# A change to a kernel

A Trainium2 kernel in raw Bass for eight cores. Each change is traced through the code before it is run; then its result is given, and at the end why.

## The inputs

From the reference program:

~~~python
kernel_name = 'mk_adj_preln_d2_adj_r2_b9fc50'
~~~

The reference program's inputs, by name, type and shape, before any split over the cores:

~~~text
x: float32 [8, 1024, 128]
adj: float32 [8, 1024, 1024]
L0_gnn_fc_w: float32 [128, 1024]
L0_gnn_fc_b: float32 [1024]
L0_gnn_q_w: float32 [128, 1]
L0_gnn_q_b: float32 [1]
L0_gnn_k_w: float32 [128, 1]
L0_gnn_k_b: float32 [1]
L0_gnn_fp_w: float32 [1024, 128]
L0_gnn_fp_b: float32 [128]
L1_gnn_w_se: float32 [3, 128]
L1_gnn_b_se: float32 [3]
L1_gnn_conv1_w: float32 [128, 128, 1]
L1_gnn_bn1_g: float32 [128]
L1_gnn_bn1_b: float32 [128]
L1_gnn_bn1_m: float32 [128]
L1_gnn_bn1_v: float32 [128]
L1_gnn_conv2_w: float32 [128, 128, 17]
L1_gnn_bn2_g: float32 [128]
L1_gnn_bn2_b: float32 [128]
L1_gnn_bn2_m: float32 [128]
L1_gnn_bn2_v: float32 [128]
L1_gnn_w_msg: float32 [128, 128]
L1_gnn_b_msg: float32 [128]
L1_gnn_w_ih: float32 [384, 256]
L1_gnn_b_ih: float32 [384]
L1_gnn_w_hh: float32 [384, 128]
L1_gnn_b_hh: float32 [384]
~~~

## The kernel

This version passes the check below. Parts that the changes do not touch are left out, as marked.

~~~python
import math
from contextlib import ExitStack
import numpy as np
import concourse.bass as bass
from concourse import mybir
F32 = mybir.dt.float32
F32R = mybir.dt.float32r
ALU = mybir.AluOpType
ACT = mybir.ActivationFunctionType
AX = mybir.AxisListType
CORES = 8
P = 128
N, D, H, S = 1024, 128, 8, 3
T = N // P
HALF = N // 2
# ... lines 16 to 24 left out
SLOPE = 0.01
HALF_C = math.exp(30.0)
HALF_SPAN = (1.0 - SLOPE) / 2
WARM_UP = (18, 4)
RING = 16
R_ROWS = 2
PARTS = ((0, 5), (5, T))
FIRST_PARTS = ((0, T // 2), (T // 2, T))
JOBS = [(0, *part) for part in FIRST_PARTS] + [(h, 0, T) for h in range(1, H - 2)] + [(h, *part) for part in PARTS for h in (H - 2, H - 1)]
# ... lines 34 to 53 left out
KQ = 2 * H
# ... lines 55 to 59 left out
def build(nc, x, adj_t_in, fc_t_in, fp_in, vecs_in, late_in, raw_in, out, r_dram):
    with ExitStack() as ctx:
        def sb(name, shape, dt=F32):
            return ctx.enter_context(nc.sbuf_tensor(name, shape, dt))
        def sem(name):
            return ctx.enter_context(nc.semaphore(name))
        with nc.sbuf_tensor("ring", [P, RING, N], F32) as ring, nc.sbuf_tensor("adj_t", [P, T, N], F32) as adj_t, \
                nc.sbuf_tensor("x_in", [P, T, D], F32) as x_in, nc.sbuf_tensor("h0", [P, T, D], F32) as h0:
# ... lines 68 to 72 left out
        kern_hi_tiles = sb("kern_hi_tiles", [P, T, N], F32R)
        msg_lo = sb("msg_lo", [P, T, D], F32R)
        msg_hi = sb("msg_hi", [P, T, D], F32R)
        h0_t = sb("h0_t", [P, N])
        x_conv_hi = sb("x_conv_hi", [P, N], F32R)
        with nc.sbuf_tensor("y", [P, T, D], F32) as y:
            pass
        pair_hi, pair_lo = sb("pair_hi", [P, PLANE], F32R), sb("pair_lo", [P, PLANE], F32R)
        with nc.sbuf_tensor("values0", [P, T, W], F32) as values0, nc.sbuf_tensor("values1", [P, T, W], F32) as values1:
# ... lines 82 to 84 left out
        with nc.sbuf_tensor("values2", [P, T, W], F32) as values2:
            pass
        dist_l = sb("dist_l", [P, T * W], F32R)[:, 0:N]
        values += [values2, sb("values3", [P, T, W])]
        with nc.sbuf_tensor("r_row0", [P, N], F32) as r_row0:
            pass
        feat = sb("feat", [P, P, T], F32R)
        with nc.sbuf_tensor("r_row1", [P, N], F32) as r_row1:
            pass
        dist_r = sb("dist_r", [P, N], F32R)
        r_row = [r_row0, r_row1]
        w_msg_dist, b_msg_dist = sb("w_msg_dist", [P, MSG_COLS]), sb("b_msg_dist", [P, MSG_COLS])
        b_dist_diag = sb("b_dist_diag", [P, S])
        kq_sb = sb("kq_sb", [P, T, 2 * H])
        k_low = sb("k_low", [P, T, H])
        r_col = sb("r_col", [P, H, T])
# ... lines 101 to 106 left out
        rden = sb("rden", [P, T])
        w_all = sb("w_all", [P, KQ + 2 * D])
        w_kq, w_val = w_all[:, 0:KQ], w_all[:, KQ:].rearrange("p (h d) -> p h d", h=2)
# ... lines 110 to 116 stand in the diff
        vecs = sb("vecs", [P, VEC_COLS])
        late = sb("late", [P, LATE_COLS])
        ones = sb("ones", [P, P])
# ... lines 120 to 123 left out
        with nc.sbuf_tensor("fc_t", [P, H, D], F32) as fc_t, nc.sbuf_tensor("fp", [P, H, D], F32) as fp:
# ... lines 125 to 135 left out
        x_conv_lo = sb("x_conv_lo", [P, N], F32R)
        h0_hi, h0_lo = (buf.rearrange("p e i -> p (e i)")[:, 0:N] for buf in (conv_hi, conv_lo))
        w_val_hi, w_val_lo = x_conv_hi[:, 0:(H - 2) * D], x_conv_lo[:, 0:(H - 2) * D]
        layer1 = sb("layer1", [P, 3, N])
# ... lines 140 to 144 left out
        kern = [ring[:, m, :] for m in range(T)]
        msg_dist = ring[:, 12:14, :].rearrange("p k n -> p (k n)")[:, 0:T * MSG_COLS].rearrange("p (t c) -> p t c", t=T)
        msg, coords = msg_dist[:, :, 0:D], msg_dist[:, :, D:MSG_COLS].rearrange("p t c -> p c t")
        sums_at = ring[:, 13, N - (S + 1) * T:N]
        squares, sq = sums_at[:, 0:S * T].rearrange("p (c t) -> p c t", c=S), sums_at[:, S * T:(S + 1) * T]
        tap_sum = h0_t.rearrange("p (k o) -> p k o", o=D)
# ... lines 151 to 154 left out
        conv_raw = ring[:, 9, :].rearrange("p (e i) -> p e i", e=2)
        h1_biased, x1_t = ring[:, 10, :].rearrange("p (f e i) -> p f e i", f=2, e=2), ring[:, 11, :]
        x1_blocks = ring[:, T - 1, :]
        x_conv, pair_raw = ring[:, 14, :], ring[:, 14, HALF:N]
        conv_part = ring[:, 13, QUARTER:QUARTER + HALF].rearrange("p (e i) -> p e i", e=2)
        r_gate, gh_half, z_gate = ring[:, 12, :], ring[:, 13, :], ring[:, 15, :]
        step, kept = ring[:, 0, :], ring[:, 1, :]
        out_t = ring[:, 2, :]
        ln = []
        for i in range(2):
            ln.append(dict(stats=sb(f"ln{i}_stats", [P, T, 6]), mv=sb(f"ln{i}_mv", [P, T, 2]),
                           var=sb(f"ln{i}_var", [P, T]), rstd=sb(f"ln{i}_rstd", [P, T]),
                           s_stats=sem(f"ln{i}_stats_ready"), s_mv=sem(f"ln{i}_moments_ready"),
                           s_var=sem(f"ln{i}_var_ready"), s_rstd=sem(f"ln{i}_rstd_ready"),
# ... lines 169 to 174 stand in the diff
        b_gate_in = vec("b_gate").rearrange("p (s g) -> p s g", s=2)
        b_dist, dist_scale, minus_lo = vec("b_dist"), vec("dist_scale"), vec("minus_lo")
        w_msg, conv1_w, w_dist, w_hh = (late[:, a:b] for a, b in (LATE["w_msg"], LATE["conv1"], LATE["w_dist"],
                                                                 LATE["w_hh"]))
        banks = ctx.enter_context(nc.psum_tensor("banks", [P, 8, HALF], F32))
        def bank_pair(i):
# ... lines 181 to 193 stand in the diff
        msg_banks = [banks[:, b, 0:3 * MSG_COLS].rearrange("p (k c) -> p k c", k=3) for b in (6, 7, 2)]
        sums_ps = [banks[:, b, :].rearrange("p (e i) -> p e i", e=2) for b in (3, 6)]
        odd_ps = [banks[:, b, 0:WIDE] for b in (0, 7)]
        dist_ps = [bank_pair(1), bank_pair(4)]
        nmp_ps = [banks[:, 3, :], banks[:, 0, :]]
        gate_h_ps, gate_r_ps = bank_pair(1), bank_pair(4)
        gate_n_ps = [banks[:, 0, :], banks[:, 3, :]]
        gate_z_pieces = [(slice(0, HALF), banks[:, 6, :]), (slice(HALF, HALF + QUARTER), banks[:, 7, 0:QUARTER]),
                         (slice(HALF + QUARTER, N), banks[:, 1, 0:QUARTER])]
        def first_values(t):
            return kqv_ps[:, t // 3, t % 3, KQ:]
        def o_block(j, i):
# ... lines 206 to 212 stand in the diff
        kq_sum_rep_ready, fp_acc_ready = sem("kq_sum_rep_ready"), sem("fp_acc_ready")
        ln_shift_ready = sem("ln_shift_ready")
        w_product, bout_product = sem("w_product"), sem("bout_product")
        kq_product, bias_product = sem("kq_product"), sem("bias_product")
        w_val_ready, w_kq_ready = sem("w_val_ready"), sem("w_kq_ready")
# ... lines 218 to 223 left out
        k_part_turned, k_max_ready, k_diag_ready = sem("k_part_turned"), sem("k_max_ready"), sem("k_diag_ready")
        k_max_spread, q_shift_ready = sem("k_max_spread"), sem("q_shift_ready")
        q_shifted, q_ready, k_low_ready = sem("q_shifted"), sem("q_ready"), sem("k_low_ready")
# ... lines 227 to 234 stand in the diff
        w_val_hi_ready, w_val_split = sem("w_val_hi_ready"), sem("w_val_split")
        tile_filled, tile_used = sem("tile_filled"), sem("tile_used")
        rden_ready, head_added, y_ready = sem("rden_ready"), sem("head_added"), sem("y_ready")
# ... lines 238 to 266 left out
        def block(buf, t):
            return buf[:, t * P:(t + 1) * P]
        def half(buf, i):
            return buf[:, i * HALF:(i + 1) * HALF]
        def tile_slot(j, t):
            return (T * j + t) % RING
        def token_columns(part):
            return slice(PARTS[part][0] * P, PARTS[part][1] * P)
        def pieces(part):
            a, b = PARTS[part][0] * P, PARTS[part][1] * P
            cuts = [a] + [c for c in (HALF,) if a < c < b] + [b]
            return [slice(c, d) for c, d in zip(cuts, cuts[1:])]
# ... lines 279 to 285 left out
        def load_x(eng, part):
            span = slice(*LN_PARTS[0][part])
            eng.dma_start(x_in[:, span, :], x[:, span, :]).then_inc(x_loaded[part], 16)
        @blk.sync
# ... lines 290 to 296 stand in the diff
                sp.dma_start(adj_t[:, 2 * i:2 * i + 2, :], adj_t_in[:, 2 * i:2 * i + 2, :]).then_inc(adj_loaded[i], 16)
            sp.wait_ge(r_stored, 16)
            for h in range(1, H):
                if h >= R_ROWS:
                    sp.wait_ge(tile_filled, T * JOB_OF_HEAD[h - R_ROWS + 1])
                sp.dma_start(r_row[h % R_ROWS][:, :], r_dram[h:h + 1, :].to_broadcast([P, N]))\
                  .then_inc(r_loaded[h % R_ROWS], 16)
                if h == R_ROWS - 1:
                    sp.dma_start(raw, raw_in).then_inc(raw_loaded, 16)
                    sp.dma_start(late[:, :], late_in).then_inc(late_loaded, 16)
            sp.wait_ge(x1_blocks_ready, 1)
            for q in range(P // BLOCK):
                for b in range(P // BLOCK):
                    src = x1_blocks[q * BLOCK:(q + 1) * BLOCK, :].rearrange("p (t d) -> p t d", t=T)
                    dst = x1_t[b * BLOCK:(b + 1) * BLOCK, :].rearrange("p (t n) -> p t n", t=T)
                    sp.dma_start(dst[:, :, q * BLOCK:(q + 1) * BLOCK], src[:, :, b * BLOCK:(b + 1) * BLOCK])\
                      .then_inc(x1_t_loaded, 16)
            for i, (cols, _) in enumerate(gate_z_pieces):
                sp.wait_ge(out_ready, i + 1)
                sp.dma_start(out[:, cols], out_t[:, cols]).then_inc(out_stored[i], 16)
            for i in range(len(gate_z_pieces)):
                sp.wait_ge(out_stored[i], 16)
        @blk.gpsimd
        def _(pool):
            pool.memset(ones[:, :], 1.0).then_inc(consts_ready, 1)
            pool.memset(minus_half[:, :], -0.5).then_inc(consts_ready, 1)
            def rstd(layer, part):
                s, span = ln[layer], slice(*LN_PARTS[layer][part])
                pool.wait_ge(s["s_mv"], part + 1)
                pool.tensor_scalar(s["var"][:, span], s["mv"][:, span, 1], EPS, None, ALU.add).then_inc(s["s_var"], 1)
                pool.wait_ge(s["s_var"], part + 1)
                pool.tensor_tensor(s["rstd"][:, span], s["var"][:, span], minus_half[:, span], ALU.pow)\
                    .then_inc(s["s_rstd"], 1)
# ... lines 330 to 337 stand in the diff
            pool.tensor_tensor(bn_tmp[:, :, 1], bn_tmp[:, :, 0], minus_half[:, 0:2], ALU.pow).then_inc(bn_step, 1)
            pool.wait_ge(late_loaded, 16)
            pool.tensor_copy(w_msg_dist[:, 0:D], w_msg)
            pool.tensor_copy(w_msg_dist[:, D:MSG_COLS], w_dist[:, 0:S]).then_inc(w_msg_dist_ready, 1)
            pool.wait_ge(values_ready, T * H)
            for buf in (conv_hi, conv_lo):
                for at in (0, PLANE - EDGE):
                    last = pool.tensor_scalar(buf[:, :, at:at + EDGE], ones[:, 0:2 * EDGE].rearrange("p (e i) -> p e i", e=2),
                                              0.0, None, ALU.mult)
            last.then_inc(pads_ready, 1)
            rstd(1, 0)
            rstd(1, 1)
        @blk.tensor
        def _(pe):
# ... lines 352 to 358 stand in the diff
                pe.wait_ge(h0_act_ready, part + 1)
                for t in range(*LN_PARTS[0][part]):
                    last = pe.transpose(block(slot_b, t), h0[:, t, :], ident)
# ... lines 362 to 364 left out
                pe.matmul(bias_ps, kq_sum_rep[:, :], vec("fcb"), start=True, stop=True).then_inc(bias_product, 1)
            def first_value_weights():
                pe.wait_ge(fp_loaded, 16)
# ... lines 368 to 385 stand in the diff
                pe.wait_ge(values_ready, T * (k + 2))
                pe.wait_ge(h0_split, 1)
                pe.wait_ge(w_val_split, 1)
                cols = slice(k // 2 * 2 * D, (k // 2 + 1) * 2 * D)
                for i in range(T // 2):
                    t = k % 2 * (T // 2) + i
                    slot = slot_b[:, i * 2 * D:(i + 1) * 2 * D]
                    pe.matmul(slot, block(h0_hi, t), w_val_hi[:, cols], start=True, stop=False)
# ... lines 394 to 405 stand in the diff
            score_bias()
            first_value_weights()
            turn_h0(1)
            pe.wait_ge(w_kq_ready, 1)
            pe.wait_ge(w_val_ready, 1)
            pe.wait_ge(b_sum_ready, 1)
            for t in range(T):
# ... lines 413 to 428 stand in the diff
                pe.matmul(rt_ps, r_col[:, :, :].rearrange("p h t -> p (h t)"), ident, start=True, stop=True)\
                  .then_inc(r_turned, 1)
            def output_bias():
                pe.wait_ge(fp_acc_ready, H)
                pe.wait_ge(vecs_loaded[1], 16)
                pe.wait_ge(values_ready, T * 5)
                pe.matmul(bout_ps, ones[:, :], fp_acc[:, :], start=True, stop=False)
                pe.matmul(bout_ps, ident, vec("fp_b"), start=False, stop=True)
                pe.wait_ge(b_diag_ready, 1)
                pe.matmul(b_coord_ps, ones[:, :], b_dist_diag[:, :], start=True, stop=True).then_inc(bout_product, 1)
            def turn_h1(part):
                pe.wait_ge(ln[1]["s_out"], part + 1)
                if part == 0:
                    pe.wait_ge(values_ready, T * H)
                a, b = PARTS[part]
                for t in range(a, b):
                    last = pe.transpose(block(h1_turn_ps[part], t - a), h1[:, t, :], ident)
# ... lines 446 to 451 stand in the diff
                    pe.wait_ge(values_ready, values_done(h, T - 1 if j == 1 else t))
                    pe.wait_ge(tile_filled, T * j + t + 1)
                    for work in side.get(t, ()):
                        work()
                    scores = ring[:, tile_slot(j, t), :]
                    for i in range(end - first):
                        last = pe.matmul(o_block(j, i), block(scores, first + i), values[h % 4][:, t, :],
                                         start=(t == 0 and i % 3 == 0), stop=(t == T - 1), skip_group_check=True)
                    last.then_inc(tile_used, 1)
# ... lines 461 to 470 stand in the diff
                    pair_values(h - 1)
                attend(j, {5: [output_bias]} if h == 3 else {T - 2: [lambda: turn_h1(0)]} if j == len(JOBS) - 1 else {})
            def project(ps, w, part, rows, done):
                for cols in pieces(part):
                    last = pe.matmul(ps[0:rows, cols], w, h1_t[:, cols], start=True, stop=True)
                last.then_inc(done, 1)
            def messages(part):
                pe.wait_ge(h1_t_ready, part + 1)
                for a, b, g in MSG_GROUPS[part]:
                    for t in range(a, b):
                        last = pe.matmul(msg_banks[g][:, t - a, :], block(h1_t, t), w_msg_dist[:, :], start=True, stop=True)
# ... lines 482 to 486 left out
            def turn_features(part):
# ... lines 488 to 490 left out
                for t in range(a, b):
                    last = pe.transpose(block(turned_ps[part], t - a), feat.bitcast(F32)[:, :, t], ident)
                last.then_inc(feat_turned, 1)
            def convolve(i, side):
                at, odd_at = i * QUARTER, (-1, QUARTER - 2)[i]
                even, mixed, odd = sums_ps[i][:, 0, :], sums_ps[i][:, 1, :], odd_ps[i]
                def product(n, ps, w, v, first=False):
                    for work in side.get(n, ()):
                        work()
                    return pe.matmul(ps, w, v, start=first, stop=False, skip_group_check=True)
# ... lines 501 to 601 left out
            for i, (cols, slot) in enumerate(gate_z_pieces):
# ... lines 603 to 605 left out
                for n, (w, v) in enumerate(terms):
                    last = pe.matmul(slot, w, v[:, cols], start=(n == 0), stop=(n == len(terms) - 1))
                last.then_inc(gate_z_product, 1)
        @blk.scalar
        def _(act):
            def copy(dst, src):
                return act.activation(dst, src, ACT.Copy)
            load_x(act, 1)
            for part, (a, b) in enumerate(LN_PARTS[0]):
                act.wait_ge(ln_shift_ready, part + 1)
                for t in range((a + b) // 2, b):
                    last = act.activation(h0[:, t, :], x_in[:, t, :], ACT.Identity, bias=ln_shift[:, t:t + 1],
                                          scale=ln[0]["rstd"][:, t:t + 1])
                last.then_inc(h0_act_ready, 1)
            act.wait_ge(kq_product, 1)
            copy(w_kq.rearrange("p (i h) -> p h i", i=2), w_kq_ps[:, :, 0:2]).then_inc(w_kq_ready, 1)
            act.wait_ge(h0_turned, 1)
# ... lines 623 to 630 stand in the diff
            act.activation(p_col[:, :, :], p_col[:, :, :], ACT.Square, scale=HALF_C)
            act.activation(v_col[:, :, :], k_low[:, :, :], ACT.Exp, scale=SLOPE).then_inc(pv_ready, 1)
# ... lines 633 to 640 stand in the diff
                                   scale=v_col[:, t, h:h + 1]).then_inc(values_ready, 1)
            def scale_pair(k):
                act.wait_ge(z_ready, 2 + k + 1)
                heads = (k // 2 * 2 + 2, k // 2 * 2 + 3)
                if k % 2 == 0:
                    for h in heads:
                        copy(values[h % 4][:, :, D:W], v_col[:, :, h:h + 1])
                for i in range(T // 2):
                    t = k % 2 * (T // 2) + i
# ... lines 650 to 669 stand in the diff
            for k in range(-1, H - 2):
                if k >= 0:
                    scale_pair(k)
                else:
# ... lines 674 to 681 stand in the diff
                    copy(b_out[:, :], bout_ps).then_inc(b_out_ready, 1)
                    act.wait_ge(raw_loaded, 16)
                    copy(conv2_hi[:, :, :].rearrange("p k o -> p (k o)"), taps_raw).then_inc(split_hi_ready, 1)
                elif k == 3:
                    copy(w_ih_hi[:, :, :].rearrange("p i n -> p (i n)"), ih_raw).then_inc(split_hi_ready, 1)
                    act.wait_ge(late_loaded, 16)
                    copy(w_hh_hi[:, :], w_hh).then_inc(w_hh_hi_ready, 1)
            def tanh_y(part):
                act.wait_ge(head_added, JOBS_DONE[part])
                span = slice(*PARTS[part])
                act.activation(y_tanh[:, span, :], y[:, span, :], ACT.Tanh, scale=0.5).then_inc(y_tanh_ready, 1)
# ... lines 693 to 695 left out
            def conv_input(part, buf, at):
                cols = token_columns(part)
                return act.activation(buf[:, :, at + cols.start // 2:at + cols.stop // 2],
                                      conv1_ps[:, cols].rearrange("p (i e) -> p e i", e=2), ACT.Relu,
                                      bias=bn_aff[:, 0, 1:2], scale=bn_aff[:, 0, 0:1])
# ... lines 701 to 706 left out
            def split_pairs_hi(part):
                a, b = token_columns(part).start // 2, token_columns(part).stop // 2
                act.wait_ge(pair_ready, part + 1)
                copy(pair_hi[:, EDGE + a:EDGE + b], pair_raw[:, a:b]).then_inc(pair_hi_ready, 1)
            def copy_features(part):
                cols = token_columns(part)
                act.wait_ge(feat_turned, part + 1)
                turned = turned_ps[part][:, 0:cols.stop - cols.start]
                copy(dist_l[:, cols], turned).then_inc(dist_ready, 1)
                copy(dist_r[0:SIDE, cols], turned[SIDE:2 * SIDE, :]).then_inc(dist_ready, 1)
# ... lines 717 to 719 left out
            copy(tap_sum_hi[:, :, :], tap_sum).then_inc(tap_sum_hi_ready, 1)
            act.wait_ge(tile_filled, T * len(JOBS))
            act.activation(feat[:, :, :], ones[:, None, 0:T].to_broadcast([P, P, T]), ACT.Copy, scale=0.0).then_inc(feat_clear, 1)
# ... lines 723 to 726 left out
            act.activation(dist_r[:, :], ones[:, None, :].to_broadcast([P, T, P]), ACT.Copy, scale=0.0).then_inc(feat_clear, 1)
# ... lines 728 to 747 left out
            copy(msg_hi[:, :, :], msg).then_inc(msg_hi_ready, 1)
            def split_kernel_hi(m):
                act.wait_ge(masked_ready, m + 1)
                copy(kern_hi[m], kern[m]).then_inc(kern_hi_ready, 1)
            def conv_hi_part(i):
                act.wait_ge(conv2_added, i + 1)
                act.activation(half(x_conv_hi, i), half(x_conv, i), ACT.Relu).then_inc(x_conv_hi_ready, 1)
            for m in range(T):
# ... lines 756 to 758 left out
                act.activation(kern[m], dist_ps[m % 2], ACT.Exp, scale=2.0).then_inc(kern_ready, 1)
# ... lines 760 to 764 left out
            copy(h1_hi[:, 0:N], h1_t[:, :]).then_inc(h1_hi_ready, 1)
            act.wait_ge(nmp_product, 1)
            for i in range(2):
                copy(half(nmp_hi, i), nmp_ps[i]).then_inc(nmp_hi_ready, 1)
            act.wait_ge(gate_h_product, 1)
            act.activation(gh_half[:, :], gate_h_ps, ACT.Identity, bias=b_gate[:, 2:3], scale=0.5).then_inc(gh_ready, 1)
# ... lines 771 to 778 left out
            for i, (cols, slot) in enumerate(gate_z_pieces):
                act.wait_ge(gate_z_product, i + 1)
                act.activation(z_gate[:, cols], slot, ACT.Tanh, bias=b_gate[:, 1:2], scale=0.5).then_inc(z_tanh_ready, 1)
        @blk.vector
        def _(dve):
            def moments(layer, src, part):
# ... lines 785 to 791 left out
                last.then_inc(s["s_mv"], 1)
            def normalise(layer, src, dst, part):
                s, (a, b) = ln[layer], LN_PARTS[layer][part]
                dve.wait_ge(s["s_rstd"], part + 1)
                if layer == 0:
                    b = (a + b) // 2
                    dve.scalar_tensor_tensor(out=ln_shift[:, b:b + 2], in0=s["mv"][:, b:b + 2, 0], scalar=-1.0,
                                             in1=s["rstd"][:, b:b + 2], op0=ALU.mult, op1=ALU.mult)\
                       .then_inc(ln_shift_ready, 1)
                for t in range(a, b):
                    last = dve.tensor_scalar(dst[:, t, :], src[:, t, :], s["mv"][:, t, 0:1], s["rstd"][:, t:t + 1],
                                             ALU.subtract, ALU.mult)
# ... lines 804 to 810 left out
            dve.tensor_scalar(kq_sum_rep[:, :], ones[:, :], vec("kq_w")[:, 0:1], vec("kq_w")[:, 1:2], ALU.mult, ALU.add)\
               .then_inc(kq_sum_rep_ready, 1)
            dve.tensor_tensor(qk_b_sum[:, :], vec("qk_b")[:, 0:1], vec("qk_b")[:, 1:2], ALU.add)\
# ... lines 814 to 818 left out
            dve.tensor_scalar(b_sum[:, :], bias_ps, qk_b_sum[:, 0:1], None, ALU.add).then_inc(b_sum_ready, 1)
            dve.wait_ge(h0_turned, 2)
            dve.tensor_scalar(half(h0_t, 1), half(slot_b, 1), 0.0, None, ALU.max).then_inc(h0_t_ready[1], 1)
            dve.wait_ge(k_scored, 1)
            dve.tensor_copy(kq_sb[:, 0:6, :].rearrange("p (b k) c -> p b k c", k=3), kqv_ps[:, 0:2, :, 0:KQ])
            dve.wait_ge(k_scored, 2)
            dve.tensor_copy(kq_sb[:, 6:T, :], kqv_ps[:, 2, 0:2, 0:KQ]).then_inc(k_ready, 1)
            dve.wait_ge(k_ready, 1)
            dve.tensor_reduce(k_part[:, :], kq_sb[:, :, 0:H].rearrange("p t h -> p h t"), AX.X, ALU.max)\
               .then_inc(k_part_ready, 1)
            dve.wait_ge(k_part_turned, 1)
            dve.tensor_reduce(k_max[:, :], kt_ps, AX.X, ALU.max).then_inc(k_max_ready, 1)
            dve.wait_ge(k_max_ready, 1)
            dve.tensor_scalar(k_diag[:, :], ident[0:H, 0:H], k_max[:, 0:1], None, ALU.mult).then_inc(k_diag_ready, 1)
# ... lines 833 to 856 stand in the diff
                        dve.tensor_scalar(fp_acc[:, :], fp[:, 0, :], vec("fcb")[:, 0:1], None, ALU.mult)\
                           .then_inc(fp_acc_ready, 1)
                        continue
                    dve.wait_ge(fp_acc_ready, h)
                    dve.scalar_tensor_tensor(out=fp_acc[:, :], in0=fp[:, h, :], scalar=vec("fcb")[:, h:h + 1],
                                             in1=fp_acc[:, :], op0=ALU.mult, op1=ALU.add).then_inc(fp_acc_ready, 1)
            def add_output_bias():
                dve.wait_ge(b_out_ready, 1)
                dve.wait_ge(head_added, JOB_OF_HEAD[5])
                dve.tensor_tensor(y[:, :, :], y[:, :, :], b_out[:, None, :].to_broadcast([P, T, D]), ALU.add)\
                   .then_inc(y_ready, 1)
            def score_tiles(j):
                h, first, end = JOBS[j]
                cols = slice(first * P, end * P)
# ... lines 871 to 877 stand in the diff
                    if j == 0 and t % 2 == 0:
# ... lines 879 to 891 stand in the diff
                dve.wait_ge(tile_used, T * (j + 1))
                if j == 0:
                    dve.wait_ge(y_ready, 1)
# ... lines 895 to 904 left out
                for i in range(blocks):
                    last = dve.scalar_tensor_tensor(out=y[:, first + i, :], in0=o_block(j, i)[:, 0:D],
                                                    scalar=rden[:, i:i + 1], in1=y[:, first + i, :], op0=ALU.mult,
                                                    op1=ALU.add)
                last.then_inc(head_added, 1)
            def late_biases():
                dve.wait_ge(bn_step, 2)
                dve.tensor_tensor(bn_aff[:, :, 0], bn[:, :, 0], bn_tmp[:, :, 1], ALU.mult).then_inc(bn_step, 1)
                dve.wait_ge(bn_step, 3)
                dve.tensor_tensor(bn_tmp[:, :, 0], bn[:, :, 2], bn_aff[:, :, 0], ALU.mult).then_inc(bn_step, 1)
                dve.tensor_scalar(bn_minus[:, :], bn_aff[:, 1, 0:1], -1.0, None, ALU.mult)
                dve.wait_ge(bn_step, 4)
                dve.tensor_tensor(bn_aff[:, :, 1], bn[:, :, 1], bn_tmp[:, :, 0], ALU.subtract).then_inc(bias_ready, 1)
                dve.tensor_tensor(b_gate[:, 0:2], b_gate_in[:, 0, 0:2], b_gate_in[:, 1, 0:2], ALU.add)
                dve.tensor_copy(b_gate[:, 2:3], b_gate_in[:, 1, 2:3]).then_inc(bn_step, 1)
                dve.wait_ge(bn_step, 5)
                dve.tensor_scalar(b_gate[:, :], b_gate[:, :], 0.5, None, ALU.mult).then_inc(bias_ready, 1)
                dve.tensor_scalar(b_dist_diag[:, :], ident[:, 0:S], b_dist[:, 1:2], None, ALU.mult).then_inc(b_diag_ready, 1)
                dve.wait_ge(vecs_loaded[1], 16)
                dve.tensor_copy(b_msg_dist[:, 0:D], vec("b_msg")).then_inc(b_msg_dist_ready, 1)
            def split_lo(n, lo, whole, hi):
                dve.wait_ge(split_hi_ready, n + 1)
                dve.tensor_tensor(lo, whole, hi.bitcast(F32), ALU.subtract).then_inc(split_ready, 1)
            def first_output(part):
                span = slice(*PARTS[part])
                dve.wait_ge(y_tanh_ready, part + 1)
                dve.scalar_tensor_tensor(out=x1[:, span, :], in0=y_tanh[:, span, :], scalar=0.5,
                                         in1=x_in[:, span, :], op0=ALU.mult, op1=ALU.add).then_inc(x1_ready, 1)
                dve.wait_ge(x1_ready, part + 1)
                moments(1, x1, part)
            def split_conv_in(part):
                cols = slice(token_columns(part).start // 2, token_columns(part).stop // 2)
# ... lines 937 to 941 left out
                dve.tensor_tensor(conv_lo[:, :, padded], conv_raw[:, :, cols], conv_hi[:, :, padded].bitcast(F32),
                                  ALU.subtract).then_inc(conv_lo_ready, 1)
            def split_pairs_lo(part):
                cols = slice(token_columns(part).start // 2, token_columns(part).stop // 2)
# ... lines 946 to 949 left out
            def sum_taps():
                dve.wait_ge(values_ready, T * H)
                dve.tensor_tensor(tap_sum, taps[:, 2:TAPS:2, :], taps[:, 1:TAPS:2, :], ALU.add).then_inc(tap_sum_ready, 1)
# ... lines 953 to 956 left out
            def messages(part):
                dve.wait_ge(b_msg_dist_ready, 2)
                for a, b, g in MSG_GROUPS[part]:
                    dve.wait_ge(msg_product, g + 1)
                    dve.tensor_tensor(msg_dist[:, a:b, :], msg_banks[g][:, 0:b - a, :],
                                      b_msg_dist[:, None, :].to_broadcast([P, b - a, MSG_COLS]), ALU.add).then_inc(msg_added, 1)
            def features(part):
# ... lines 964 to 968 left out
                dve.tensor_tensor(squares[:, :, a:b], s, s, ALU.mult).then_inc(squares_ready, 1)
# ... lines 970 to 988 left out
                dve.tensor_tensor(q_lo, sums, q_hi.bitcast(F32), ALU.subtract).then_inc(feat_ready, 1)
# ... lines 990 to 992 left out
            def mask_kernel(m):
                dve.wait_ge(kern_ready, m + 1)
                dve.tensor_tensor(kern[m], kern[m], adj_t[:, m, :], ALU.mult).then_inc(masked_ready, 1)
            def split_messages():
                dve.wait_ge(msg_hi_ready, 1)
                dve.wait_ge(x1_ready, 2)
                dve.tensor_tensor(msg_lo[:, :, :], msg, msg_hi[:, :, :].bitcast(F32), ALU.subtract).then_inc(msg_split, 1)
            def split_kernel_lo(m):
                dve.wait_ge(kern_hi_ready, m + 1)
                dve.tensor_tensor(kern_lo[m], kern[m], kern_hi[m].bitcast(F32), ALU.subtract).then_inc(kern_split, 1)
            def conv_add(i):
                scale, minus = bn_aff[:, 1, 0:1], bn_minus[:, 0:1]
                odd = odd_ps[i]
                x_even, x_odd = (half(x_conv, i).rearrange("p (i e) -> p e i", e=2)[:, e, :] for e in range(2))
# ... lines 1007 to 1011 left out
                dve.scalar_tensor_tensor(out=part, in0=sums_ps[i], scalar=scale, in1=h1_biased[:, i], op0=ALU.mult,
                                         op1=ALU.add).then_inc(conv_mixed, 1)
                dve.wait_ge(conv_mixed, 2 * i + 1)
                dve.scalar_tensor_tensor(out=part[:, 1, :], in0=sums_ps[i][:, 0, :], scalar=minus, in1=part[:, 1, :],
                                         op0=ALU.mult, op1=ALU.add).then_inc(conv_mixed, 1)
                dve.scalar_tensor_tensor(out=x_even, in0=odd[:, i:i + QUARTER], scalar=scale, in1=part[:, 0, :],
                                         op0=ALU.mult, op1=ALU.add)
                dve.wait_ge(conv_mixed, 2 * i + 2)
                dve.scalar_tensor_tensor(out=x_odd, in0=odd[:, i + 1:i + 1 + QUARTER], scalar=minus, in1=part[:, 1, :],
                                         op0=ALU.mult, op1=ALU.add).then_inc(conv2_added, 1)
            def conv_lo_part(i):
                dve.wait_ge(x_conv_hi_ready, i + 1)
                dve.scalar_tensor_tensor(out=half(x_conv_lo, i), in0=half(x_conv, i), scalar=0.0,
# ... lines 1025 to 1031 stand in the diff
            dve.wait_ge(h0_hi_ready, 1)
# ... lines 1033 to 1039 stand in the diff
                elif j < 3:
                    add_head(j)
                    score_tiles(j + 2)
# ... lines 1043 to 1049 left out
                elif j == JOB_OF_HEAD[2]:
                    dve.tensor_scalar(x_in[:, :, :], x_in[:, :, :], 0.5, None, ALU.add).then_inc(x_half_ready, 1)
# ... lines 1052 to 1058 left out
                elif j == JOB_OF_HEAD[5]:
                    sum_taps()
                    dve.wait_ge(w_hh_hi_ready, 1)
                    dve.tensor_tensor(w_hh_lo[:, :], w_hh, w_hh_hi[:, :].bitcast(F32), ALU.subtract).then_inc(w_hh_split, 1)
# ... lines 1063 to 1096 left out
            dve.tensor_tensor(h1_lo[:, 0:N], h1_t[:, :], h1_hi[:, 0:N].bitcast(F32), ALU.subtract).then_inc(h1_split, 1)
# ... lines 1098 to 1102 left out
            dve.tensor_tensor(kept[:, :], h1_t[:, :], x1_t[:, :], ALU.add).then_inc(kept_ready, 1)
            dve.wait_ge(gh_ready, 1)
            for i in range(2):
                dve.wait_ge(r_ready, i + 1)
                dve.scalar_tensor_tensor(out=half(gh_half, i), in0=half(r_gate, i), scalar=1.0, in1=half(gh_half, i),
                                         op0=ALU.add, op1=ALU.mult).then_inc(rgh_ready, 1)
            for i in range(2):
                dve.wait_ge(gate_n_product, i + 1)
                dve.wait_ge(rgh_ready, i + 1)
                dve.tensor_tensor(half(r_gate, i), gate_n_ps[i], half(gh_half, i), ALU.add).then_inc(n_added, 1)
            for i in range(2):
                dve.wait_ge(n_ready, i + 1)
                dve.tensor_tensor(half(step, i), half(h1_t, i), half(r_gate, i), ALU.subtract).then_inc(step_ready, 1)
            dve.wait_ge(kept_ready, 1)
            for i, (cols, _) in enumerate(gate_z_pieces):
                dve.wait_ge(z_tanh_ready, i + 1)
                dve.wait_ge(step_ready, 1 if i == 0 else 2)
                dve.scalar_tensor_tensor(out=out_t[:, cols], in0=z_gate[:, cols], scalar=1.0, in1=step[:, cols],
                                         op0=ALU.subtract, op1=ALU.mult).then_inc(step_scaled, 1)
                dve.wait_ge(step_scaled, i + 1)
                dve.scalar_tensor_tensor(out=out_t[:, cols], in0=out_t[:, cols], scalar=0.5, in1=kept[:, cols],
                                         op0=ALU.mult, op1=ALU.add).then_inc(out_ready, 1)
# ... lines 1125 to 1131 left out
def kernel(**inputs):
# ... lines 1133 to 1139 left out
    def rows(v):
# ... lines 1141 to 1161 left out
    vec_parts = dict(
        ident=np.eye(P, dtype=np.float32), k_rep=np.broadcast_to(l0("k_w"), (P, P)),
# ... lines 1164 to 1174 left out
    shared = dict(
        fc_t=np.ascontiguousarray(l0("fc_w").reshape(D, H, D).transpose(2, 1, 0).reshape(P, H * D)),
        fp=np.ascontiguousarray(l0("fp_w").reshape(H, D, D).transpose(1, 0, 2).reshape(P, H * D)),
# ... lines 1178 to 1190 left out
~~~

## The check

Each version is built for the chip and then run in the instruction-level simulator with its race detector on. The run must end, and the outputs must be finite and agree with the reference within bounds. A version can fail by a data race, a semaphore race, a deadlock, NaN or inf, wrong values, a read of memory that it has not written, or a refusal by the build. The simulator fills memory that was never written with NaN and refuses most reads of bytes that still belong to an earlier tile. The race detector takes semaphore waits and drains, with what follows from them, as order. Queue order serves between TensorE's matmuls and transposes, except in the row-tile case below; on another engine it does not order a compute instruction's write after an earlier compute instruction's read, whatever the distance. It also counts as data races, when nothing orders them, two engines on one PSUM bank and 32-partition quadrant, reads included; two matmuls from different row tiles of one tiling mode into one bank and quadrant; and two Pool instructions in which different Q7 cores both read or both write the same 16 partitions, the cores being counted from each operand's start partition. A wait on an engine's compute instruction covers its earlier compute instructions. Most reads of SBUF or PSUM bytes last written under another tensor's name are refused, padding included.

## Change 1, to the kernel above

~~~diff
--- before.py
+++ after.py
@@ -110,7 +110,6 @@
         kq_sum_rep = sb("kq_sum_rep", [P, P])
         b_sum = sb("b_sum", [P, H])
         qk_b_sum = sb("qk_b_sum", [P, 1])
-        wq_rep = sb("wq_rep", [P, P])
         q_shift = sb("q_shift", [P, H])
         fp_acc = sb("fp_acc", [P, D])
         b_out = sb("b_out", [P, D])
@@ -169,6 +168,7 @@
                            s_out=sem(f"ln{i}_normalised")))
         y_tanh = sb("y_tanh", [P, T, D])
         ln_shift = sb("ln_shift", [P, T])
+        w_rest = y_tanh[:, 0:H - 2, :].rearrange("p h d -> p (h d)")
         def vec(name):
             return vecs[:, VEC[name][0]:VEC[name][1]]
         ident, bn = vec("ident"), vec("bn").rearrange("p (l v) -> p l v", l=2)
@@ -181,13 +181,13 @@
             return banks[:, i:i + 2, :].rearrange("p c n -> p (c n)")
         o_ps = [banks[:, 0:3, :], banks[:, 3:6, :]]
         slot_b = bank_pair(6)
-        q0_ps = bank_pair(1)
+        r0_ps = [banks[:, 2, :], banks[:, 5, :]]
         w_kq_ps, bias_ps = banks[:, 5, :].rearrange("p (h c) -> p h c", h=H), banks[:, 4, 0:H]
         w_first_ps = banks[:, 0, 0:2 * D]
         kt_ps, km_ps = banks[0:H, 0, 2 * P:3 * P], banks[:, 0, 3 * P:3 * P + H]
         kqv_ps = banks[:, 3:6, 0:3 * (KQ + D)].rearrange("p b (k c) -> p b k c", k=3)
-        rt_ps = banks[0:H * T, 5, 3 * P:4 * P]
-        w_rest_ps, bout_ps = slot_b[:, 0:(H - 2) * D], slot_b[:, (H - 2) * D:(H - 1) * D]
+        rt_ps = banks[0:H * T, 3, 0:P]
+        w_rest_ps, bout_ps = [banks[:, 6, :], banks[:, 1, 0:2 * D]], slot_b[:, (H - 2) * D:(H - 1) * D]
         b_coord_ps = slot_b[:, (H - 1) * D:(H - 1) * D + S]
         h1_turn_ps = [banks[:, 6:8, :].rearrange("p c n -> p (c n)")[:, 0:5 * P], banks[:, 2, 0:3 * P]]
         conv1_ps, turned_ps = bank_pair(4), [bank_pair(6), banks[:, 1, :]]
@@ -206,7 +206,7 @@
             return o_ps[j % 2][:, i // 3, (i % 3) * W:(i % 3 + 1) * W]
         x_loaded = [sem(f"x_loaded{i}") for i in range(2)]
         vecs_loaded = [sem(f"vecs_loaded{i}") for i in range(2)]
-        fc_loaded, fp_loaded = sem("fc_loaded"), sem("fp_loaded")
+        fc_loaded, fp_loaded = [sem(f"fc_loaded{i}") for i in range(2)], sem("fp_loaded")
         adj_loaded = [sem(f"adj_loaded{i}") for i in range(T // 2)]
         late_loaded, raw_loaded = sem("late_loaded"), sem("raw_loaded")
         consts_ready = sem("consts_ready")
@@ -227,8 +227,7 @@
         p_half_ready, pv_ready = sem("p_half_ready"), sem("pv_ready")
         r_half_ready, r_col_ready = sem("r_half_ready"), sem("r_col_ready")
         r_turned, r_turned_read, r_stored = sem("r_turned"), sem("r_turned_read"), sem("r_stored")
-        wq_rep_ready, q0_product = sem("wq_rep_ready"), sem("q0_product")
-        q0_ready, r0_half_ready, r0_ready = sem("q0_ready"), sem("r0_half_ready"), sem("r0_ready")
+        r0_product, w_rest_ready = sem("r0_product"), sem("w_rest_ready")
         r_loaded = [sem(f"r_loaded{i}") for i in range(R_ROWS)]
         z_ready, values_ready = sem("z_ready"), sem("values_ready")
         h0_hi_ready, h0_split = sem("h0_hi_ready"), sem("h0_split")
@@ -290,7 +289,8 @@
         def _(sp):
             load_x(sp, 0)
             sp.dma_start(vecs[:, 0:VEC_FIRST], vecs_in[:, 0:VEC_FIRST]).then_inc(vecs_loaded[0], 16)
-            sp.dma_start(fc_t.rearrange("p h i -> p (h i)"), fc_t_in).then_inc(fc_loaded, 16)
+            for i in range(2):
+                sp.dma_start(half(fc_t.rearrange("p h i -> p (h i)"), i), half(fc_t_in, i)).then_inc(fc_loaded[i], 16)
             sp.dma_start(fp.rearrange("p h d -> p (h d)"), fp_in).then_inc(fp_loaded, 16)
             sp.dma_start(vecs[:, VEC_FIRST:], vecs_in[:, VEC_FIRST:]).then_inc(vecs_loaded[1], 16)
             for i in range(T // 2):
@@ -330,8 +330,6 @@
             pool.wait_ge(consts_ready, 2)
             rstd(0, 0)
             rstd(0, 1)
-            pool.wait_ge(w_kq_ready, 1)
-            pool.tensor_scalar(wq_rep[:, :], ones[:, :], w_kq[:, H:H + 1], None, ALU.mult).then_inc(wq_rep_ready, 1)
             pool.wait_ge(vecs_loaded[0], 16)
             pool.tensor_scalar(bn_tmp[:, :, 0], bn[:, :, 3], EPS, None, ALU.add).then_inc(bn_step, 1)
             pool.wait_ge(bn_step, 1)
@@ -352,7 +350,7 @@
             pe.wait_ge(consts_ready, 1)
             for i in range(sum(WARM_UP)):
                 if i == WARM_UP[0]:
-                    pe.wait_ge(ln[0]["s_mv"], 2)
+                    pe.wait_ge(ln[0]["s_mv"], 1)
                 pe.matmul(block(slot_b, 0), ones[:, :], ones[:, :], start=True, stop=True)
             def turn_h0(part):
                 pe.wait_ge(ln[0]["s_out"], part + 1)
@@ -368,18 +366,18 @@
                 for h in range(2):
                     last = pe.matmul(block(w_first_ps, h), fc_t[:, h, :], fp[:, h, :], start=True, stop=True)
                 last.then_inc(w_product, 1)
-            def other_value_weights():
-                pe.wait_ge(values_ready, 2 * T)
-                for h in range(2, H):
-                    last = pe.matmul(block(w_rest_ps, h - 2), fc_t[:, h, :], fp[:, h, :], start=True, stop=True)
+            def other_value_weights(first, end):
+                for h in range(first, end):
+                    last = pe.matmul(w_rest_ps[h // 6][:, (h - 2) % 4 * D:((h - 2) % 4 + 1) * D], fc_t[:, h, :], fp[:, h, :],
+                                     start=True, stop=True)
                 last.then_inc(w_product, 1)
             def scores_and_values(t):
                 last = pe.matmul(kqv_ps[:, t // 3, t % 3, :], block(h0_t, t), w_all[:, 0:KQ + D], start=True, stop=True)
                 if t in (5, T - 1):
                     last.then_inc(k_scored, 1)
-            def head_values(h):
-                for t in range(T):
-                    last = pe.matmul(block(slot_b, t), block(h0_t, t), w_val[:, h, :], start=True, stop=True)
+            def second_values(*tiles):
+                for t in tiles:
+                    last = pe.matmul(block(slot_b, t), block(h0_t, t), w_val[:, 1, :], start=True, stop=True)
                     if t % (T // 2) == T // 2 - 1:
                         last.then_inc(z_ready, 1)
             def pair_values(k):
@@ -394,12 +392,18 @@
                     pe.matmul(slot, block(h0_hi, t), w_val_lo[:, cols], start=False, stop=False)
                     last = pe.matmul(slot, block(h0_lo, t), w_val_hi[:, cols], start=False, stop=True)
                 last.then_inc(z_ready, 1)
-            def spread_q0(i):
-                cols = slice(i * N // 4, (i + 1) * N // 4)
-                pe.matmul(q0_ps[:, cols], wq_rep[:, :], h0_t[:, cols], start=True, stop=True).then_inc(q0_product, 1)
+            def spread_rows(i):
+                pe.wait_ge(r_col_ready, 1)
+                if i == 1:
+                    pe.wait_ge(values_ready, T)
+                for t in range(T // 2):
+                    column = r_col[:, 0, i * T // 2 + t:i * T // 2 + t + 1]
+                    last = pe.matmul(block(r0_ps[i], t), column.to_broadcast([P, P]), ident, start=True, stop=True)
+                last.then_inc(r0_product, 1)
             pe.wait_ge(vecs_loaded[0], 16)
-            pe.wait_ge(fc_loaded, 16)
             for h in range(H):
+                if h % (H // 2) == 0:
+                    pe.wait_ge(fc_loaded[h // (H // 2)], 16)
                 last = pe.matmul(w_kq_ps[:, h, :], fc_t[:, h, :], vecs[:, 0:KQ_WIDE], start=True, stop=True)
             last.then_inc(kq_product, 1)
             turn_h0(0)
@@ -413,16 +417,18 @@
                 if t % (T // 2) == 0:
                     pe.wait_ge(h0_t_ready[t // (T // 2)], 1)
                 scores_and_values(t)
-            pe.wait_ge(wq_rep_ready, 1)
-            spread_q0(0)
+            other_value_weights(2, 6)
             pe.wait_ge(k_part_ready, 1)
             pe.transpose(kt_ps, k_part[:, :], ident).then_inc(k_part_turned, 1)
-            spread_q0(1)
+            other_value_weights(6, H)
             pe.wait_ge(k_diag_ready, 1)
             pe.matmul(km_ps, ones[0:H, :], k_diag[:, :], start=True, stop=True).then_inc(k_max_spread, 1)
-            spread_q0(2)
-            spread_q0(3)
-            head_values(1)
+            second_values(4, 5, 6, 7)
+            pe.wait_ge(w_rest_ready, 1)
+            second_values(0)
+            spread_rows(0)
+            second_values(1, 2, 3)
+            pe.wait_ge(w_rest_ready, 2)
             def turn_query_rows():
                 pe.wait_ge(r_col_ready, 1)
                 pe.wait_ge(values_ready, T)
@@ -446,6 +452,8 @@
                 last.then_inc(h1_turned, 1)
             def attend(j, side):
                 h, first, end = JOBS[j]
+                if j == 1:
+                    pe.wait_ge(r_turned_read, 1)
                 if j >= 2:
                     pe.wait_ge(head_added, j - 1)
                 for t in range(T):
@@ -461,10 +469,8 @@
             for j in range(len(JOBS)):
                 h = JOBS[j][0]
                 if h == 0:
-                    attend(j, {4: [turn_query_rows]} if j == 0 else {1: [other_value_weights]})
+                    attend(j, {4: [turn_query_rows, lambda: spread_rows(1)]} if j == 0 else {})
                     continue
-                if h == 1:
-                    pe.wait_ge(r_turned_read, 1)
                 if h == 4:
                     pe.wait_ge(b_out_ready, 1)
                 if j == JOB_OF_HEAD[h] and h < H - 1:
@@ -623,8 +629,14 @@
             act.activation(half(h0_t, 0), half(slot_b, 0), ACT.Relu).then_inc(h0_t_ready[0], 1)
             act.wait_ge(w_product, 1)
             copy(w_val[:, 0:2, :].rearrange("p h d -> p (h d)"), w_first_ps).then_inc(w_val_ready, 1)
-            act.wait_ge(q0_ready, 1)
-            act.activation(half(r_row[0], 0), half(r_row[0], 0), ACT.Exp, scale=-HALF_SPAN).then_inc(r0_half_ready, 1)
+            act.wait_ge(w_product, 2)
+            copy(w_rest[:, 0:4 * D], w_rest_ps[0]).then_inc(w_rest_ready, 1)
+            act.wait_ge(w_product, 3)
+            copy(w_rest[:, 4 * D:], w_rest_ps[1]).then_inc(w_rest_ready, 1)
+            act.wait_ge(q_ready, 1)
+            act.activation(r_col[:, :, :], r_col[:, :, :], ACT.Exp, scale=-HALF_SPAN).then_inc(r_half_ready, 1)
+            act.wait_ge(r_half_ready, 1)
+            act.activation(r_col[:, :, :], r_col[:, :, :], ACT.Square, scale=HALF_C).then_inc(r_col_ready, 1)
             act.wait_ge(k_low_ready, 1)
             act.activation(p_col[:, :, :], k_low[:, :, :], ACT.Exp, scale=HALF_SPAN).then_inc(p_half_ready, 1)
             act.wait_ge(p_half_ready, 1)
@@ -633,8 +645,8 @@
             act.wait_ge(pv_ready, 1)
             def scale_values(h):
                 for t in range(T):
-                    if h > 0 and t % (T // 2) == 0:
-                        act.wait_ge(z_ready, 2 * (h - 1) + t // (T // 2) + 1)
+                    if h == 1 and t == 0:
+                        act.wait_ge(z_ready, 2)
                     if t == 0:
                         copy(values[h][:, :, D:W], v_col[:, :, h:h + 1])
                     act.activation(values[h][:, t, 0:D], first_values(t) if h == 0 else block(slot_b, t), ACT.Copy,
@@ -650,20 +662,12 @@
                     for h in heads:
                         act.activation(values[h % 4][:, t, 0:D], slot_b[:, (2 * i + h % 2) * D:(2 * i + h % 2 + 1) * D],
                                        ACT.Copy, scale=v_col[:, t, h:h + 1]).then_inc(values_ready, 1)
-            def query_rows():
-                act.wait_ge(q_ready, 1)
-                act.activation(r_col[:, :, :], r_col[:, :, :], ACT.Exp, scale=-HALF_SPAN).then_inc(r_half_ready, 1)
-                act.wait_ge(r_half_ready, 1)
-                act.activation(r_col[:, :, :], r_col[:, :, :], ACT.Square, scale=HALF_C).then_inc(r_col_ready, 1)
             def store_query_rows():
                 act.wait_ge(r_turned, 1)
                 copy(r_turned_sb[:, :], rt_ps).then_inc(r_turned_read, 1)
                 act.wait_ge(r_turned_read, 1)
                 act.dma_start(r_dram.rearrange("h (t n) -> (h t) n", t=T), r_turned_sb[:, :]).then_inc(r_stored, 16)
             scale_values(0)
-            act.wait_ge(q0_ready, 2)
-            act.activation(half(r_row[0], 1), half(r_row[0], 1), ACT.Exp, scale=-HALF_SPAN).then_inc(r0_half_ready, 1)
-            query_rows()
             store_query_rows()
             scale_values(1)
             copy(h0_hi, h0_t[:, :]).then_inc(h0_hi_ready, 1)
@@ -674,8 +678,8 @@
                     act.wait_ge(ln[0]["s_out"], 2)
                     act.wait_ge(h0_act_ready, 2)
                     act.activation(y[:, :, :], h0[:, :, :], ACT.Relu).then_inc(y_ready, 1)
-                    act.wait_ge(w_product, 2)
-                    copy(w_val_hi, w_rest_ps).then_inc(w_val_hi_ready, 1)
+                    act.wait_ge(w_rest_ready, 2)
+                    copy(w_val_hi, w_rest).then_inc(w_val_hi_ready, 1)
                 if k == 2:
                     act.wait_ge(bout_product, 1)
                     copy(b_msg_dist[:, D:MSG_COLS], b_coord_ps).then_inc(b_msg_dist_ready, 1)
@@ -833,24 +837,13 @@
             dve.wait_ge(k_max_spread, 1)
             dve.wait_ge(b_sum_ready, 1)
             dve.tensor_tensor(q_shift[:, :], km_ps, b_sum[:, :], ALU.add).then_inc(q_shift_ready, 1)
+            dve.wait_ge(q_shift_ready, 1)
+            dve.tensor_tensor(r_col[:, :, :].rearrange("p h t -> p t h"), kq_sb[:, :, H:KQ],
+                              q_shift[:, None, :].to_broadcast([P, T, H]), ALU.add).then_inc(q_shifted, 1)
+            dve.wait_ge(q_shifted, 1)
+            dve.tensor_scalar(r_col[:, :, :], r_col[:, :, :], 0.0, None, ALU.max).then_inc(q_ready, 1)
             dve.tensor_tensor(k_low[:, :, :], kq_sb[:, :, 0:H], km_ps[:, None, :].to_broadcast([P, T, H]), ALU.subtract)\
                .then_inc(k_low_ready, 1)
-            dve.wait_ge(q_shift_ready, 1)
-            def shift_q0(i):
-                dve.wait_ge(q0_product, 2 * (i + 1))
-                dve.tensor_scalar(half(r_row[0], i), half(q0_ps, i), q_shift[:, 0:1], 0.0, ALU.add, ALU.max)\
-                   .then_inc(q0_ready, 1)
-            def square_q0(i):
-                dve.wait_ge(r0_half_ready, i + 1)
-                dve.scalar_tensor_tensor(out=half(r_row[0], i), in0=half(r_row[0], i), scalar=HALF_C ** 2,
-                                         in1=half(r_row[0], i), op0=ALU.mult, op1=ALU.mult).then_inc(r0_ready, 1)
-            shift_q0(0)
-            square_q0(0)
-            def query_columns():
-                dve.tensor_tensor(r_col[:, :, :].rearrange("p h t -> p t h"), kq_sb[:, :, H:KQ],
-                                  q_shift[:, None, :].to_broadcast([P, T, H]), ALU.add).then_inc(q_shifted, 1)
-                dve.wait_ge(q_shifted, 1)
-                dve.tensor_scalar(r_col[:, :, :], r_col[:, :, :], 0.0, None, ALU.max).then_inc(q_ready, 1)
             def sum_output_bias():
                 for h in range(H):
                     if h == 0:
@@ -871,7 +864,7 @@
                 if j == 0:
                     dve.wait_ge(pv_ready, 1)
                 if h == 0:
-                    dve.wait_ge(r0_ready, j + 1)
+                    dve.wait_ge(r0_product, j + 1)
                 elif JOB_OF_HEAD[h] == j:
                     dve.wait_ge(r_loaded[h % R_ROWS], 16 * ((h - 1) // R_ROWS + 1))
                 for t in range(T):
@@ -879,13 +872,10 @@
                         dve.wait_ge(adj_loaded[t // 2], 16)
                     if T * j + t >= RING:
                         dve.wait_ge(tile_used, T * j + t + 1 - RING)
-                    dve.scalar_tensor_tensor(out=ring[:, tile_slot(j, t), cols], in0=r_row[h % R_ROWS][:, cols],
+                    rows = r0_ps[j] if h == 0 else r_row[h % R_ROWS][:, cols]
+                    dve.scalar_tensor_tensor(out=ring[:, tile_slot(j, t), cols], in0=rows,
                                              scalar=p_col[:, t, h:h + 1], in1=adj_t[:, t, cols], op0=ALU.max,
                                              op1=ALU.mult).then_inc(tile_filled, 1)
-                    if j == 0 and t == 1:
-                        query_columns()
-                    if j == 0 and t == 3:
-                        shift_q0(1)
             def add_head(j):
                 h, first, end = JOBS[j]
                 blocks = end - first
@@ -1025,7 +1015,6 @@
                                          in1=half(x_conv_hi, i).bitcast(F32), op0=ALU.max,
                                          op1=ALU.subtract).then_inc(x_conv_ready, 1)
             score_tiles(0)
-            square_q0(1)
             score_tiles(1)
             dve.wait_ge(h0_t_ready[0], 1)
             dve.wait_ge(h0_t_ready[1], 1)
@@ -1033,7 +1022,7 @@
             dve.tensor_tensor(h0_lo, h0_t[:, :], h0_hi.bitcast(F32), ALU.subtract).then_inc(h0_split, 1)
             add_head(0)
             dve.wait_ge(w_val_hi_ready, 1)
-            dve.tensor_tensor(w_val_lo, w_rest_ps, w_val_hi.bitcast(F32), ALU.subtract).then_inc(w_val_split, 1)
+            dve.tensor_tensor(w_val_lo, w_rest, w_val_hi.bitcast(F32), ALU.subtract).then_inc(w_val_split, 1)
             for j in range(len(JOBS)):
                 if j == 0:
                     score_tiles(2)
~~~

### Trace

1. Hunks in order.
 - `wq_rep` (512 bytes per partition) is dropped. `w_rest` becomes a view of `y_tanh[:, 0:6, :]`.
 - `q0_ps` (banks 1-2) is replaced by `r0_ps` = banks 2 and 5. `rt_ps` moves from bank 5 to bank 3. `w_rest_ps` becomes bank 6 plus 256 columns of bank 1.
 - Semaphores: `fc_loaded` is split in two, five query-zero semaphores go, and `r0_product` and `w_rest_ready` come.
 - SP loads `fc_t` in two halves. Pool loses the `wq_rep` product and its wait.
 - PE: the warm-up waits for `s_mv` 1, the value weights move early, head 1 values change order, `spread_rows` is new, and the `r_turned_read` wait moves to `j == 1`.
 - ACT: `w_rest` copies are added, the `r_col` Exp/Square is moved up, and the `z_ready` wait becomes 2.
 - DVE: `r_col` is computed before `k_low`, and score tiles of head 0 read PSUM.

2. Split load. `half(fc_t..., i)` covers columns 512i to 512i+511, which is four heads of D = 128. PE waits `fc_loaded[0]` at h = 0 and `fc_loaded[1]` at h = 4, each for 16 from one DMA. Head 7 is read after both. Later uses of `fc_t` are on PE behind those waits. `fp_loaded` is still waited for in `first_value_weights`. No gap.

3. Warm-up. The matmuls write `slot_b` from `ones`, covered by `consts_ready`. Does `s_mv` 1 instead of 2 uncover anything? `turn_h0` waits for `s_out` and `h0_act_ready` itself, and the writes to `slot_b` are both on PE, where the Trainium skill says matmuls complete in program order. The loosened wait changes timing only.

4. Value weights. h = 2..5 give `h // 6` = 0 and slots 0..3 of bank 6. h = 6, 7 give bank 1, slots 0 and 1. Bank 6 last held the first half of `h0` turned, read by ACT with `h0_t_ready[0]`, and bank 7 the second half, read by DVE with `h0_t_ready[1]`. PE waits for both at t = 0 and t = 4 of the score loop, before `other_value_weights(2, 6)`. `w_product` goes 1 (first pair), 2, 3, all by PE. ACT waits for 2 and copies 512 columns, then for 3 and copies 256: 768 = 6·128, the size of `w_rest`. The head order agrees with the old contiguous layout.

5. Head 1 values. Tiles 4..7 go to bank 7 and t = 7 raises `z_ready` to 1. After `w_rest_ready` 1 (ACT's read of bank 6 done), tiles 0, then 1..3 go to bank 6 and t = 3 raises it to 2. Could ACT take `z_ready` 1 as the first half, as before? No: `if h == 1 and t == 0: act.wait_ge(z_ready, 2)` covers all eight. The total is still 2, so `scale_pair(0)` waiting for 3 fits.

6. Bank 1 is read by ACT for `w_rest` while PE writes banks 0, 7 and 6. `attend(0)` has four blocks: i = 0..2 in bank 0, i = 3 in bank 1. PE waits `w_rest_ready` 2 before it, so ACT is finished. Bank 0 also holds `km_ps`, now read by `k_low` after `q_ready`. `attend(0)` needs `tile_filled` 1, raised by DVE after `k_low` in its own stream, and a wait covers earlier ones. Bank 0 is clear.

7. `spread_rows(0)`. The stationary operand is `column.to_broadcast([P, P])` and the moving one `ident`: out[m, n] = sum over k of col[k]·I[k, n] = col[n]. Blocks t = 0..3 in bank 2 hold tokens 0..511; i = 1 gives columns 4..7 in bank 5, tokens 512..1023. Each `start=True` clears bits, not data, per the Trainium skill, so the four blocks coexist. `r_col` comes from DVE (add, max), ACT Exp, then Square with scale HALF_C: the old formula HALF_C²·e². Each in-place step waits for the preceding one: `q_shifted`, `q_ready`, `r_half_ready`.

8. Bank 5 and bank 3. `kqv_ps` spans banks 3-5 and is read by DVE into `kq_sb` and by ACT through `first_values`. `spread_rows(1)` waits for `values_ready` 8, which closes ACT, and for `r_col_ready`, which follows DVE's copies. `turn_query_rows` waits for the same pair before writing bank 3. ACT reads `rt_ps`; `attend(1)` writes banks 3 and 4 only after `r_turned_read` 1. During `attend(1)` DVE reads bank 5, not touched by it.

9. Release of the row banks. `attend(2)` (head 1, eight blocks) writes banks 0..2 after `head_added` 1, which DVE raises in `add_head(0)`, later than both `score_tiles(0)` and `score_tiles(1)`. `attend(3)` writes banks 3..5 after `head_added` 2. Both reads are behind.

10. DVE operands. `in0=rows` is [P, 512] from PSUM, `in1=adj_t[:, t, cols]` 512 columns from SBUF, the scalar a [P, 1] pointer: one PSUM tensor input, which the skill page on PSUM allows. j = 0 waits `r0_product` 1, j = 1 waits 2.

11. Cycles. ACT: `w_product` 2 and 3, then `q_ready`. PE reaches `w_product` 3 after `k_part_ready` only; `k_max_spread` follows `k_diag_ready`; DVE then gives `q_ready` with no need of ACT's `w_rest`. PE waits `w_rest_ready` 1, then `r_col_ready`, both ahead in ACT's stream. `score_tiles(1)` needs `spread_rows(1)`, run at t = 4 of `attend(0)`, which needs only `tile_filled` 5 from `score_tiles(0)` and ACT's head 0 values. ACT's `store_query_rows` needs `r_turned` from that same spot, and ACT's head 1 scaling follows with `z_ready` already 2. No cycle appears.

12. `w_rest` in `y_tanh`. First write is by ACT under that tensor's own name; readers are ACT's `w_val_hi` copy (behind `w_rest_ready` 2) and DVE's `w_val_lo` (behind `w_val_hi_ready`). The later Tanh write waits for `head_added` at the end of the jobs; DVE's read comes before `add_head(1)`, and DVE itself waited for ACT's read. Ordered. The allocations inside lines 125-135 are left out; the printed lines put `x_conv_lo` and `layer1` (16 KiB) between the freed `fc_t`/`fp` (8 KiB) and `y_tanh`.

13. `r_row[0]` is now first written by the DMA for head 2, and read after `r_loaded[0]` 16. Head 0 no longer reads it. Pool's removed wait on `w_kq_ready` guarded only `wq_rep`.

14. Weighing: no fault found. The riskiest new access is DVE's long read of banks 2 and 5 beside PE's accumulation, closed by `pe.wait_ge(head_added, j - 1)` and by the job 0 and 1 blocks staying in banks 0-1 and 3-4. The forecast is that the version passes.

Verdict before the run: it passes the check (chance of passing: 88 in 100).

### Result

The version passed the check. It also gave the right result on a Trainium2 chip.

## Why change 1 passed

A near version failed with a data race:

~~~text
PsumBankConflict: PSUM bank conflict (core 0): Activation READ(banks) and the earlier PE WRITE(banks) both use PSUM bank 7, partitions 0-31, and nothing orders them: the earlier instruction is PE instruction #59 and engine Activation is only synchronized with PE instructions through #56.
Prior Instruction I-215 :  PE Matmult out=[dt.float32@banks_set+3968:[[4096, 128], [1, 128]]] in=[dt.float32@w_all_set+144:[[272, 128], [1, 128]], dt.float32@h0_t_set+896:[[1024, 128], [1, 128]]] start_tensor_calc=True stop_tensor_calc=True tile_size=(128, 128) tile_position=(0, 0) 
[cut]
~~~

From that version to this one (the hunks that bear on the fault; 3 others are left out):

~~~diff
--- before.py
+++ after.py
@@ -188,5 +188,5 @@
         kqv_ps = banks[:, 3:6, 0:3 * (KQ + D)].rearrange("p b (k c) -> p b k c", k=3)
         rt_ps = banks[0:H * T, 3, 0:P]
-        w_rest_ps, bout_ps = slot_b[:, 0:(H - 2) * D], slot_b[:, (H - 2) * D:(H - 1) * D]
+        w_rest_ps, bout_ps = [banks[:, 6, :], banks[:, 1, 0:2 * D]], slot_b[:, (H - 2) * D:(H - 1) * D]
         b_coord_ps = slot_b[:, (H - 1) * D:(H - 1) * D + S]
         h1_turn_ps = [banks[:, 6:8, :].rearrange("p c n -> p (c n)")[:, 0:5 * P], banks[:, 2, 0:3 * P]]
@@ -369,7 +369,7 @@
             def other_value_weights(first, end):
                 for h in range(first, end):
-                    last = pe.matmul(block(w_rest_ps, h - 2), fc_t[:, h, :], fp[:, h, :], start=True, stop=True)
-                if end == H:
-                    last.then_inc(w_product, 1)
+                    last = pe.matmul(w_rest_ps[h // 6][:, (h - 2) % 4 * D:((h - 2) % 4 + 1) * D], fc_t[:, h, :], fp[:, h, :],
+                                     start=True, stop=True)
+                last.then_inc(w_product, 1)
             def scores_and_values(t):
                 last = pe.matmul(kqv_ps[:, t // 3, t % 3, :], block(h0_t, t), w_all[:, 0:KQ + D], start=True, stop=True)
@@ -418,15 +418,16 @@
                     pe.wait_ge(h0_t_ready[t // (T // 2)], 1)
                 scores_and_values(t)
-            other_value_weights(2, 5)
+            other_value_weights(2, 6)
             pe.wait_ge(k_part_ready, 1)
             pe.transpose(kt_ps, k_part[:, :], ident).then_inc(k_part_turned, 1)
-            other_value_weights(5, H)
+            other_value_weights(6, H)
             pe.wait_ge(k_diag_ready, 1)
             pe.matmul(km_ps, ones[0:H, :], k_diag[:, :], start=True, stop=True).then_inc(k_max_spread, 1)
-            second_values(6, 7)
+            second_values(4, 5, 6, 7)
             pe.wait_ge(w_rest_ready, 1)
-            second_values(0, 1, 2)
+            second_values(0)
             spread_rows(0)
-            second_values(3, 4, 5)
+            second_values(1, 2, 3)
+            pe.wait_ge(w_rest_ready, 2)
             def turn_query_rows():
                 pe.wait_ge(r_col_ready, 1)
@@ -630,5 +631,7 @@
             copy(w_val[:, 0:2, :].rearrange("p h d -> p (h d)"), w_first_ps).then_inc(w_val_ready, 1)
             act.wait_ge(w_product, 2)
-            copy(w_rest, w_rest_ps).then_inc(w_rest_ready, 1)
+            copy(w_rest[:, 0:4 * D], w_rest_ps[0]).then_inc(w_rest_ready, 1)
+            act.wait_ge(w_product, 3)
+            copy(w_rest[:, 4 * D:], w_rest_ps[1]).then_inc(w_rest_ready, 1)
             act.wait_ge(q_ready, 1)
             act.activation(r_col[:, :, :], r_col[:, :, :], ACT.Exp, scale=-HALF_SPAN).then_inc(r_half_ready, 1)
~~~

The easiest place to break is the `w_rest` copy on ACT while PE goes on to head 1's values in `slot_b`, banks 6 and 7. The rule comes from the PSUM skill page and the check: PE writing and ACT reading one bank and quadrant must be ordered, even at disjoint columns.

The near version had `w_rest_ps` as 768 columns of `slot_b`: all of bank 6 and columns 0-255 of bank 7. Its `copy(w_rest, w_rest_ps)` waited for `w_product` 2 and no later PE count, and PE ran `second_values(6, 7)` before its `w_rest_ready` wait. The message's output offset 3968 is 7·512 + 384, bank 7, and `h0_t` offset 896 is tile 7. The ACT reader is cut from the message, but the counts give it: back from tile 7 as #59 come tile 6, the `km_ps` matmul and, as #56, the last value weight, which raises `w_product` to 2. ACT's next wait, on `q_ready`, already covers the `km_ps` matmul through DVE, so the only ACT read of bank 7 bounded by #56 is that copy.

Here `w_rest_ps` is `[banks[:, 6, :], banks[:, 1, 0:2 * D]]`, so the copies read banks 6 and 1. `second_values(4, 5, 6, 7)` writes only bank 7. Bank 6 is rewritten by `second_values(0)` after `pe.wait_ge(w_rest_ready, 1)`, and bank 1 is next written in `attend` after `pe.wait_ge(w_rest_ready, 2)`.

The trace in hindsight. The forecast was right. Steps 4 to 6 decided it: heads 2-5 in bank 6, heads 6-7 in bank 1, tiles 4-7 in bank 7, and both `w_rest_ready` waits before reuse. Step 11 is false in "which needs only `tile_filled` 5 from `score_tiles(0)` and ACT's head 0 values": `spread_rows` also has `pe.wait_ge(r_col_ready, 1)`. PE had already passed that wait in `spread_rows(0)`, so no cycle follows. Step 12 rested on left-out lines for `JOBS_DONE` ("at the end of the jobs") and for the allocations between `fc_t` and `y_tanh`. Its "at the end of the jobs" is too late for part 0: `turn_h1(0)` runs inside the last job and waits for part 0's normalised output, so that Tanh write comes before the last job ends. It is still behind DVE's read, since part 0 needs every head's add. The simulator pass settles those doubts for the checker, and the separate chip run gave the right result. Step 14 named the DVE row-bank read as riskiest; the near run broke instead at the copy that steps 4 to 6 closed.

To carry over. When PE products move earlier beside an ACT copy out of PSUM, list the whole banks the copy spans and check that every PE write issued after the copy's wait value is either in other banks or quadrants, or ordered after the copy, for instance by a wait on the copy's own increment or on that of a later ACT compute instruction.
